# A change to a kernel

A Trainium2 kernel in raw Bass. Each change is traced through the code before it is run; then its result is given, and at the end why.

## The inputs

The reference program's inputs, by name, type and shape:

~~~text
x: float32 [4, 56, 56, 128]
L0_conv_ln1_w: float32 [128]
L0_conv_ln1_b: float32 [128]
L0_conv_w_qkv: float32 [128, 384]
L0_conv_b_qkv: float32 [384]
L0_conv_rpb: float32 [4, 49]
L0_conv_w_proj: float32 [128, 128]
L0_conv_b_proj: float32 [128]
L0_conv_ln2_w: float32 [128]
L0_conv_ln2_b: float32 [128]
L0_conv_w_fc1: float32 [128, 512]
L0_conv_b_fc1: float32 [512]
L0_conv_w_fc2: float32 [512, 128]
L0_conv_b_fc2: float32 [128]
L1_attn_Wq: float32 [128, 128]
L1_attn_bq: float32 [128]
L1_attn_Wk: float32 [128, 128]
L1_attn_bk: float32 [128]
L1_attn_Wv: float32 [128, 128]
L1_attn_bv: float32 [128]
L1_ffn_sigma: float32 [16]
L1_ffn_phi: float32 [4096, 16]
L1_ffn_M_u: float32 [4, 3, 128, 128]
L1_ffn_M_phi_plus: float32 [4, 16, 128, 128]
L1_ffn_M_phi_minus: float32 [4, 16, 128, 128]
L1_ffn_log_weights: float32 [4]
L1_ffn_gumbel: float32 [4]
~~~

## The kernel

This version passes the check below. Parts that the changes do not touch are left out, as marked.

~~~python
import concourse.bass as bass
from concourse import mybir
from concourse.alu_op_type import AluOpType as ALU
from contextlib import ExitStack
import numpy as np
F32 = mybir.dt.float32
BF16 = mybir.dt.bfloat16
I32 = mybir.dt.int32
ACT = mybir.ActivationFunctionType
NB, T, C, NH, HD = 4, 3136, 128, 4, 32
G = 98
TB = 112
NJ = 7
# ... lines 14 to 16 left out
SC = HD ** -0.5
BIG = 1.0e30
FC, NCH, SLOTS = 28, 28, 784
# ... lines 20 to 22 left out
NT = 49
LEAD = 11
class Chain:
    def __init__(self, sem):
        self.sem, self.n = sem, 0
    def tick(self, ins):
        self.n += 1
        ins.then_inc(self.sem, 1)
class Carver:
    def __init__(self, buf):
        self.buf, self.at = buf, 0
    def part(self, dims, parts=128):
        n = int(np.prod(dims))
        v = self.buf[0:parts, self.at:self.at + n]
        self.at += n
        if len(dims) == 2:
            return v.rearrange("p (a b) -> p a b", a=dims[0])
        if len(dims) == 3:
            return v.rearrange("p (a b c) -> p a b c", a=dims[0], b=dims[1])
        return v
def col_of(a):
    return a.rearrange("(p o) -> p o", o=1)
# ... lines 45 to 50 left out
    first, rest, fill = {}, {}, {}
    def put(at, firsts="", rests="", fills="", n=0, half=0):
# ... lines 53 to 84 left out
        a0 = LEAD + NT * b + 13 + 6 * NJ + 15
# ... lines 86 to 90 left out
        a1 = a0 + 3 + wait + (NJ, NJ, 4, 1)[b] * i
        put(a1 - (b == 3 and i > 0), rests="a_pre", n=g)
        put(a1, fills="a_apply", n=g)
# ... lines 94 to 100 left out
    for i, at in enumerate((7, 8, 10, 11, 12, 14)):
# ... lines 102 to 109 left out
        for half in range(2):
# ... lines 111 to 124 left out
        for half in range(2):
# ... lines 126 to 134 left out
    for at, (w, i) in enumerate(SPECTRUM_ORDER):
# ... lines 136 to 163 left out
    for x, at in ((2, 13), (3, 16), (6, 19), (7, 22), (0, 29)):
# ... lines 165 to 173 left out
        kept = tile((5, "keep"))
        order += tile((3, "inv")) + [x for x in kept if x not in done] + tile((7, "row")) + first.get(u, [])
        order += tile((4, "turn"), (3, "snorm"), (2, "prob"), (6, "out"), (3, "v_load"), (0, "scores"))
# ... lines 177 to 181 left out
        cut = next((i + 1 for i, (k, _) in enumerate(parts) if k in MIDDLE), 0)
# ... lines 183 to 189 left out
    at = {event: i for i, event in enumerate(order)}
    table, banks = {}, [(-1, None)] * 4
# ... lines 192 to 203 left out
class Front:
    def __init__(self, nc, ctx, D, S, chains):
        self.D, self.S = D, S
        self.dve_steps, self.pool_steps = chains["dve"], chains["pool"]
        self.order = order_ab()
        self.banks = bank_table(self.order)
        sb = lambda name, shape, dt=F32: ctx.enter_context(nc.sbuf_tensor(name, shape, dt))
# ... lines 211 to 218 left out
        self.ident = sb("ident", [128, 128])
# ... lines 220 to 230 left out
        self.half = z.part([4])
# ... lines 232 to 251 left out
        self.lg, self.tm, self.sg = w.part([8]), w.part([24]), w.part([4])
# ... lines 253 to 256 left out
        self.vf = A[0:64, 2864:3088]
# ... lines 258 to 261 left out
    def rows(self, g):
        return self.row(g).rearrange("j (m c) -> j m c", m=4)
# ... lines 264 to 266 left out
    def bank(self, e, k, n, f=0):
        i, free = self.banks[k, n, f]
        if free:
            e.wait_ge(self.S[free[0]], free[1])
        return self.psum[(0, 1, 5, 7)[i]]
# ... lines 272 to 278 left out
        S = self.S
# ... lines 280 to 410 left out
    def load_columns(self, e):
        S, D, col = self.S, self.D, self.col
        for i, a in enumerate((D["ln1_w"], D["ln1_b"])):
            e.dma_start(col[:, i:i + 1], col_of(a)).then_inc(S["d_first"], 16)
        e.dma_start(col[:, 2:4], D["b_qkv"][0:256].rearrange("(i p) -> p i", p=128), allow_slow_non_contiguous=True).then_inc(S["d_first"], 16)
        e.dma_start(self.rowb[:, 0, :], row_of(D["b_qkv"][256:384])).then_inc(S["d_bv"], 16)
# ... lines 417 to 422 stand in the diff
        S, col = self.S, self.col
        for k, n in self.order:
# ... lines 425 to 487 left out
            elif k == "m_xt":
# ... lines 489 to 493 left out
                e.activation(self.XTm, self.filled("m_turn", n)[:, 0:448], ACT.Identity, bias=col[:, 5:6],
                             scale=col[:, 4:5]).then_inc(S["xtm"], 1)
# ... lines 496 to 502 left out
            elif k == "c_xt":
                e.wait_ge(S["tc"], n + 1)
                if n >= 8:
# ... lines 506 to 513 stand in the diff
                if i == 0:
                    e.wait_ge(S["mturn"], c + 1)
# ... lines 516 to 519 left out
                src = self.filled("p_turn", c) if i == 0 else self.mr
                e.activation(self.mo[i][:, 0:wide], src[:, 0:wide], ACT.Copy).then_inc(S["cast"], 1)
            elif k == "p_root":
                for i in range(2):
# ... lines 524 to 537 stand in the diff
    def moments(self, v, k, n):
        ch, g, ms = self.dve_steps, n // 2, (2 * (n % 2), 2 * (n % 2) + 1)
# ... lines 540 to 555 left out
    def vector(self, v):
        S, ch = self.S, self.dve_steps
        for k, n in self.order:
# ... lines 559 to 670 left out
                v.tensor_tensor(self.dif, self.mp, self.mm, ALU.subtract).then_inc(S["mixed"], 1)
                v.wait_ge(S["mixed"], 10 * n + 9)
                v.tensor_tensor(self.mp, self.mp, self.mm, ALU.add).then_inc(S["mixed"], 1)
            elif k == "p_rest":
# ... lines 675 to 677 left out
                src = self.mr if i else self.filled("p_turn", c)
                v.tensor_tensor(self.mr[:, 0:wide], src[:, 0:wide], self.mo[i][:, 0:wide], ALU.subtract).then_inc(S["rest"], 1)
            elif k == "p_root":
# ... lines 681 to 687 stand in the diff
                    v.wait_ge(ch.sem, ch.n)
                    ch.tick(v.tensor_tensor(sg[:, 3:4], sg[:, 3:4], s, ALU.mult))
# ... lines 690 to 696 stand in the diff
                c, i = n // 3, n % 3
                cs = slice(224 * c, 224 * c + 224)
# ... lines 699 to 709 left out
    def pick(self, v):
        S, ch, w, lg, tm, mk = self.S, self.dve_steps, self.D["wsel"], self.lg, self.tm, self.mk
        z, y, eq, h = tm[:, 0:4], tm[:, 4:8], tm[:, 8:12], tm[:, 12:16]
        v.wait_ge(S["d_pick"], 16 * 7)
        ch.tick(v.tensor_tensor(z, lg[:, 0:4], lg[:, 4:8], ALU.add))
# ... lines 715 to 722 stand in the diff
        v.wait_ge(ch.sem, ch.n)
        ch.tick(v.reduce_max(tm[:, 16:17], y, mybir.AxisListType.X))
        v.wait_ge(ch.sem, ch.n)
# ... lines 726 to 742 left out
        S, w = self.S, self.D["wsel"]
        c, half, pair = n // 4, n // 2 % 2, n % 2
        wide = 1 if c == 8 and half else 2
        dst = (self.mp, self.mm)[half][:, 0:wide, :]
# ... lines 747 to 760 left out
        ch, mv, rs = self.pool_steps, self.mv[k][g % 2], self.rs[k][g % 2]
# ... lines 762 to 766 left out
        ins = q.tensor_tensor(rs, rs, self.half[0:TB, :], ALU.pow)
# ... lines 768 to 775 left out
        S, ch = self.S, self.pool_steps
# ... lines 777 to 848 left out
    def clear_columns(self, e, b, zero, done):
# ... lines 850 to 856 stand in the diff
            e.dma_start(self.wpr, D["w_proj"]).then_inc(S["d_rest"], 16)
            e.dma_start(self.wf1, D["w_fc1"]).then_inc(S["d_rest"], 16)
            e.dma_start(self.wf2, D["w_fc2"].rearrange("(i p) c -> p i c", p=128)).then_inc(S["d_rest"], 16)
# ... lines 860 to 863 left out
        zero, planes = self.PT[2], D["biasD"]
# ... lines 865 to 871 stand in the diff
        self.load_x(e, 0, 1, 2).then_inc(S["d_xb"], 16)
        e.wait_ge(S["d_big"], 16)
        e.wait_ge(S["cleared"], 5)
        for h in range(NH):
            dst = bass.AP(planes.tensor, h * 1456 + 42, [[183, 8], [14, 7], [1, 7]])
# ... lines 877 to 893 left out
        S, D = self.S, self.D
# ... lines 895 to 995 left out
FRONT_SIGNALS = ("""
# ... lines 997 to 1003 stand in the diff
SPECTRUM_PIECES = [(2, 3, 4, 0, 5, 1, 6, 7, 8, 9)] * (2 * NB)
SPECTRUM_ORDER = [(0, 0), (0, 1)] + [(w + (i < 2), i) for w in range(2 * NB) for i in SPECTRUM_PIECES[w]
                                     if w + (i < 2) < 2 * NB]
SPECTRUM_USE = {piece: i for i, piece in enumerate(SPECTRUM_ORDER)}
# ... lines 1008 to 1010 left out
    n, part = x // 2, x % 2
# ... lines 1012 to 1023 left out
class Spectrum:
    def __init__(self, D, S, front):
        self.D, self.S, self.f, self.pool_steps = D, S, front, front.pool_steps
# ... lines 1027 to 1031 left out
        self.spin = self.F[:, 1568:1574].rearrange("p (k a) -> p k a", a=2)
# ... lines 1033 to 1038 left out
        self.rev = w.part([G], G)
# ... lines 1040 to 1049 left out
        S = self.S
# ... lines 1051 to 1089 left out
        S = self.S
# ... lines 1091 to 1113 left out
        S = self.S
# ... lines 1115 to 1147 left out
    def sync(self, e, k, n):
        S, D = self.S, self.D
        if k == "f_rev":
# ... lines 1151 to 1157 stand in the diff
            b, mp = n // 2, n % 2
            rows = lambda x: D["Un"][b, 392 * x:392 * x + 392, 256 * mp:256 * mp + 256].rearrange("(a p) x -> p a x", p=G)
# ... lines 1160 to 1190 left out
class Filters:
    STAGES = 2 * NCH
    def __init__(self, nc, ctx, D, S, chains):
        self.D, self.S, self.pool_steps = D, S, chains["pool"]
        sb = lambda name, shape, dt=F32: ctx.enter_context(nc.sbuf_tensor(name, shape, dt))
        self.banks = D["banks"]
# ... lines 1197 to 1200 left out
        self.YS = sb("YS", [128, 14, 128])
# ... lines 1202 to 1223 left out
        at = 512 * (t % (8 if t < 32 else 4))
        return self.banks[:, at:at + 512].rearrange("p (e x) -> p e x", x=256)[:, :, 0:224]
    def tensor(self, e):
        S = self.S
        for k, s, i in self.order():
            P, half, par = s // 4, s // 2 % 2, s % 2
            if k == "filter":
# ... lines 1231 to 1243 left out
                for q in range(2):
                    M, V = self.M[:, par, 64 * half + 2 * i + q, :], self.V[P % 2][:, par, :]
# ... lines 1246 to 1252 left out
            elif k == "sums":
                gp, q = i // 2, (par, 2 + par)[i % 2]
                ch, bk = gp // 7, gp // 4
                p = self.banks[:, 2048 + 128 * gp:2176 + 128 * gp]
                if i == 0:
                    e.wait_ge(S["gm_act"], 16 * (s + 1))
                    e.wait_ge(S["gm_dve"], 16 * (s + 1))
                if s % 4 == 0 and i in (0, 14):
                    e.wait_ge(S["u7"], 2 * P + ch + 2 if s or i else 1)
# ... lines 1262 to 1268 stand in the diff
                    ins = e.matmul(p[32 * x:32 * x + 32, :], self.U7[(2 * P + ch) % 3][:, sl, 8 * (3 - q):8 * (3 - q) + 32],
                                   self.Gm[:, par, r:r + 2, :], start=par == 0 and i % 8 == 0,
# ... lines 1271 to 1280 left out
    def scalar(self, e):
        S = self.S
        for k, s, i in self.order():
# ... lines 1284 to 1305 stand in the diff
            q.wait_ge(S["d_once" if c == 1 else "d_ul"], 32 if c == 1 else 16 * max(c, 1))
            if c >= 3:
                q.wait_ge(S["sums"], 28 * (4 * ((c - 3) // 2) + 3) + 14 * ((c - 3) % 2 + 1))
            q.wait_ge(S[f"d_tw{c % 2}"], 16 * (c // 2 + 1))
            if c:
                q.wait_ge(S["u7"], c + 1)
            for s0, s1 in ((0, 12), (12, FC)) if c == 0 else ((0, FC),):
# ... lines 1313 to 1334 stand in the diff
        q.wait_ge(ch.sem, ch.n)
        q.tensor_tensor(spare, R, cc[1], ALU.mult)
        ch.tick(q.tensor_tensor(re, re, im, ALU.add))
        q.wait_ge(ch.sem, ch.n)
# ... lines 1339 to 1344 stand in the diff
            if k == "v_load":
                if c >= 2:
                    e.wait_ge(S["gmm"], 128 * (c - 1))
                load_spectra(e, D, S, c)
            elif k == "load":
                if c >= 2:
                    e.wait_ge(S["u7"], c)
                    load_twiddles(e, D, S, c)
# ... lines 1353 to 1391 stand in the diff
INVERSE_USES = [("two", 0), ("four", 0), ("two", 1), ("four", 1), ("straight", 0), ("crossed", 0), ("straight", 1), ("crossed", 1),
                ("two", 2), ("four", 2), ("straight", 2), ("crossed", 2), ("turn", 0)]
# ... lines 1394 to 1396 left out
INVERSE_ORDER = ("two0 four0 two1 four1 two2 four2 straight0 crossed0 straight1 crossed1 straight2 crossed2 " + " ".join(
    f"two{t} four{t} straight{t} crossed{t}" for t in range(3, 16))).split()
INVERSE_DONE = {use: INVERSE_ORDER.index(use[0] + str(use[1])) + 1 for use in INVERSE_USES if use[0] != "turn"}
class Inverse:
    def __init__(self, nc, ctx, D, S, chains):
# ... lines 1402 to 1424 stand in the diff
    def wait_bank(self, e, kind, t):
        i = INVERSE_USES.index((kind, t)) - 8
        if i >= 0:
            k, u = INVERSE_USES[i]
# ... lines 1429 to 1440 stand in the diff
        n, q = t // 2, t % 2
        p, x, cut = self.bank(kind, t), G * q, t < 2
        for c in range(2):
            table, k, s = {("straight", 0): (2, 1, 1), ("straight", 1): (1, 0, 0),
                           ("crossed", 0): (0, 1, 0), ("crossed", 1): (2, 0, 1)}[kind, c]
            for a in blocks:
                ins = e.matmul(p[:, 256 * c:256 * c + 256], self.ODT[:, table, a, x:x + G], self.BF[n % 2][:, k, s, a],
                               start=a == 0 and (c == 0 or not cut), stop=a == 1 and (c == 1 or not cut))
# ... lines 1449 to 1474 stand in the diff
            self.even(e, "four", t)
# ... lines 1476 to 1480 left out
            if t % 2 == 0:
                e.wait_ge(S["fixed"], 2 * n + 2)
                e.wait_ge(S["bf"], 4 * n + 4)
            self.wait_bank(e, "straight", t)
# ... lines 1485 to 1492 stand in the diff
    def scalar(self, e):
        S = self.S
# ... lines 1495 to 1508 left out
        S, w, n, q = self.S, self.D["wsel"], t // 2, t % 2
# ... lines 1510 to 1515 left out
    def turned(self, e, t):
        S, w, n, q = self.S, self.D["wsel"], t // 2, t % 2
        p = self.bank("turn", t)
        e.wait_ge(S["tmm"], t + 1)
        for x, k in ((0, 1), (1, 0)):
            at = 8 + 4 * k + 3 - q
            e.activation(self.RN[n % 3][:, k, 3 - q], p[:, 256 * x:256 * x + 256], ACT.Copy, scale=w[0:G, at:at + 1]
                         ).then_inc(S["turned"], 1)
    def keep_half(self, e, t):
        e.wait_ge(self.S["idft"], INVERSE_DONE["two", t])
        if t >= 2:
            e.wait_ge(self.S["gh"], 2 * (t - 2) + 2)
        e.activation(self.PB[t % 2][:, :], self.bank("two", t), ACT.Copy).then_inc(self.S["half"], 1)
# ... lines 1529 to 1586 stand in the diff
        v.wait_ge(S["idft"], INVERSE_DONE["four", t])
        v.tensor_tensor(gh[:, 0, :], pa, pb[:, :], ALU.add).then_inc(S["gh"], 1)
# ... lines 1589 to 1598 stand in the diff
        ch.tick(v.scalar_tensor_tensor(self.EO[:, 0], crossed, self.sin[:, q:q + 1], gh[:, 0, :], ALU.mult, ALU.add))
        v.wait_ge(ch.sem, ch.n - 1)
        v.scalar_tensor_tensor(sc[:, 1], crossed, self.cos[:, q:q + 1], self.EO[:, 1], ALU.mult, ALU.add).then_inc(S["rows"], 1)
# ... lines 1602 to 1635 stand in the diff
        q.wait_ge(S["d_t2b"], 48)
# ... lines 1637 to 1642 left out
        for name, count, rows in (("turned", 30, slice(0, 4, 3)), ("kept", 32, slice(1, 2)), ("turned", 32, slice(2, 3))):
# ... lines 1644 to 1649 left out
    def add_rows(self, q, n, rows):
        for k in range(2):
# ... lines 1652 to 1665 stand in the diff
    with ExitStack() as ctx:
        names = FRONT_SIGNALS + SPECTRUM_SIGNALS + FILTER_SIGNALS + INVERSE_SIGNALS
        S = {n: ctx.enter_context(nc.semaphore(n)) for n in names}
        chains = {n: Chain(ctx.enter_context(nc.semaphore(f"chain_{n}"))) for n in ("dve", "pool")}
        dr = lambda name, shape, dt=F32: nc.dram_tensor(name, shape, dt, kind="Internal").ap()
        banks = ctx.enter_context(nc.psum_tensor("banks", [128, 8 * 512], F32))
        zone = ctx.enter_context(nc.sbuf_tensor("zone", [128, 16384], F32))
        D = dict(x=x, ln1_w=ln1_w, ln1_b=ln1_b, w_qkv=w_qkv, b_qkv=b_qkv, rpb=rpb, w_proj=w_proj, b_proj=b_proj,
                 ln2_w=ln2_w, ln2_b=ln2_b, w_fc1=w_fc1, b_fc1=b_fc1, w_fc2=w_fc2, b_fc2=b_fc2,
                 Wq=Wq, bq=bq, Wk=Wk, bk=bk, Wv=Wv, bv=bv, sigma=sigma, phi=phi, M_u=M_u, M_pp=M_pp, M_pm=M_pm,
# ... lines 1676 to 1688 stand in the diff
        pe, act, dve, pool, sp = nc.tensor, nc.scalar, nc.vector, nc.gpsimd, nc.sync
# ... lines 1690 to 1713 left out
def tables():
# ... lines 1715 to 1722 left out
    spin = np.stack([np.cos(th(near, 1.0)), np.sin(th(near, 1.0)), -np.sin(th(near, 1.0))]).reshape(3, 2, 98).transpose(2, 0, 1)
# ... lines 1724 to 1731 left out
    fwd = np.concatenate([fev.transpose(3, 0, 1, 2, 4).reshape(98, 1568), spin.reshape(98, 6)], 1)
    jj = np.arange(784)[:, None].astype(float)
    fs = slots[None, :].astype(float)
    V = np.empty((784, 784, 2))
# ... lines 1736 to 1738 left out
    vdft = V.reshape(8, 98, 1568).transpose(1, 0, 2)
# ... lines 1740 to 1742 left out
    tw = np.stack([tc, ts, tci]).reshape(3, NCH, FC).transpose(1, 0, 2)
# ... lines 1744 to 1750 left out
    pair = 4.0 * np.arange(196)[:, None]
# ... lines 1752 to 1760 stand in the diff
    fwd, vdft, tw, inv = tables()
    ar = np.zeros((2, 6, NCH, 2, FC, 2), np.float32)
    ar[:, 0:3, :, 0, :, 0] = 1
# ... lines 1764 to 1773 stand in the diff
    import concourse.bacc as _bacc
# ... lines 1775 to 1779 left out
    for name, a in [(n, inputs[n]) for n in _INS] + list(consts.items()):
        a = _np.ascontiguousarray(a)
        arrays[f"in_{name}_dram"] = a
        args.append(nc.dram_tensor(f"in_{name}_dram", a.shape, _mybir.dt.from_np(a.dtype), kind="ExternalInput").ap())
    args.append(nc.dram_tensor("out_0_dram", (4, 56, 56, 128), _mybir.dt.float32, kind="ExternalOutput").ap())
# ... lines 1785 to 1787 left out
~~~

## The check

Each version is built for the chip and then run in the instruction-level simulator with its race detector on. The run must end, and the outputs must be finite and agree with the reference within bounds. A version can fail by a data race, a semaphore race, a deadlock, NaN or inf, wrong values, a read of memory that it has not written, or a refusal by the build. The simulator fills memory that was never written with NaN and refuses most reads of bytes that still belong to an earlier tile.

## Change 1, to the kernel above

~~~diff
--- before.py
+++ after.py
@@ -417,6 +417,7 @@
         for i, a in enumerate((D["ln2_w"], D["ln2_b"])):
             e.dma_start(col[:, 4 + i:5 + i], col_of(a)).then_inc(S["d_rest"], 16)
         e.dma_start(col[:, 6:10], D["b_fc1"].rearrange("(i p) -> p i", p=128), allow_slow_non_contiguous=True).then_inc(S["d_rest"], 16)
+        e.dma_start(D["wsel"][:, 16:17], col_of(D["c_id"][128])).then_inc(S["d_rest"], 16)
         for i, a in enumerate((D["b_proj"], D["b_fc2"], D["bq"], D["bk"], D["bv"])):
             e.dma_start(self.rowb[:, 1 + i, :], row_of(a)).then_inc(S["d_rest"], 16)
     def scalar(self, e):
@@ -506,8 +507,8 @@
                     e.wait_ge(S["app"], n - 7)
                 e.activation(self.XTa[n % 8], self.filled("m_cov", n, 1)[:, 0:448], ACT.Copy).then_inc(S["xta"], 1)
             elif k == "p_pick":
-                e.wait_ge(S["pz"], 1)
-                e.activation(self.tm[:, 4:8], self.tm[:, 0:4], ACT.Exp, accum_out=self.tm[:, 17:18]).then_inc(S["pexp"], 1)
+                e.wait_ge(S["pick_dve"], 1)
+                e.activation(self.tm[:, 4:8], self.tm[:, 0:4], ACT.Exp, accum_out=self.tm[:, 17:18]).then_inc(S["pick_act"], 1)
             elif k == "p_cast":
                 c, i = n // 3, n % 3
                 wide = 512 if c < 8 else 384
@@ -524,14 +525,14 @@
                     if i == 0:
                         e.wait_ge(S["d_pick"], 16 * 7)
                     else:
-                        e.wait_ge(S["root"], 1)
-                    e.activation(self.sg[:, i + 1:i + 2], self.sg[:, i:i + 1], ACT.Sqrt).then_inc(S["sqrt"], 1)
+                        e.wait_ge(S["pick_dve"], 2)
+                    e.activation(self.sg[:, i + 1:i + 2], self.sg[:, i:i + 1], ACT.Sqrt).then_inc(S["pick_act"], 1)
             elif k in ("f_dft", "f_part"):
                 self.spec.scalar(e, k, n)
             elif k == "p_vf":
                 e.wait_ge(S["vmul"], 2 * n + 2)
                 if n == 0:
-                    e.wait_ge(S["root"], 2)
+                    e.wait_ge(S["pick_dve"], 3)
                 else:
                     e.wait_ge(S["vcut"], n)
                 e.activation(self.vf, self.filled("p_vdft", 2 * n)[0:64, 0:224], ACT.Copy, scale=self.sg[0:64, 2:3]).then_inc(S["vf"], 1)
@@ -681,7 +682,7 @@
                 sg = self.sg
                 for i in range(2):
                     s, r = sg[:, i:i + 1], sg[:, i + 1:i + 2]
-                    v.wait_ge(S["sqrt"], i + 1)
+                    v.wait_ge(S["pick_act"], i + 2)
                     ch.tick(v.tensor_scalar(sg[:, 3:4], r, 1e-30, None, ALU.max))
                     v.wait_ge(ch.sem, ch.n)
                     ch.tick(v.reciprocal(sg[:, 3:4], sg[:, 3:4]))
@@ -690,7 +691,7 @@
                     v.wait_ge(ch.sem, ch.n)
                     ch.tick(v.tensor_tensor(r, r, sg[:, 3:4], ALU.add))
                     v.wait_ge(ch.sem, ch.n)
-                    v.tensor_scalar(r, r, 0.5, None, ALU.mult).then_inc(S["root"], 1)
+                    v.tensor_scalar(r, r, 0.5, None, ALU.mult).then_inc(S["pick_dve"], 1)
             elif k in ("f_turn", "f_fold", "f_rotate"):
                 self.spec.vector(v, k, n)
             elif k == "p_cut":
@@ -715,8 +716,8 @@
         v.wait_ge(ch.sem, ch.n)
         ch.tick(v.reduce_max(tm[:, 16:17], z, mybir.AxisListType.X))
         v.wait_ge(ch.sem, ch.n)
-        v.tensor_scalar(z, z, tm[:, 16:17], None, ALU.subtract).then_inc(S["pz"], 1)
-        v.wait_ge(S["pexp"], 1)
+        v.tensor_scalar(z, z, tm[:, 16:17], None, ALU.subtract).then_inc(S["pick_dve"], 1)
+        v.wait_ge(S["pick_act"], 1)
         ch.tick(v.reciprocal(tm[:, 18:19], tm[:, 17:18]))
         v.wait_ge(ch.sem, ch.n)
         ch.tick(v.tensor_scalar(y, y, tm[:, 18:19], None, ALU.mult))
@@ -850,7 +851,7 @@
         for c in (0, PW - 3):
             e.dma_start(self.D["Vd"][b, 3:PW - 3, c:c + 3, :].rearrange("r w c -> r (w c)"), zero[0:56, 0:384]
                         ).then_inc(done, 16)
-    n_rest = 16 * (2 + 1 + 5 + 3 + 3)
+    n_rest = 16 * (2 + 1 + 1 + 5 + 3 + 3)
     def setup(self, e, part):
         S, D = self.S, self.D
         if part == 3:
@@ -865,7 +866,7 @@
         e.dma_start(self.rp, bass.AP(D["rpb"].tensor, 0, [[49, NH], [0, 8], [1, 49]])).then_inc(S["d_rp"], 16)
         self.load_x(e, 0, 0, 1).then_inc(S["d_xa"], 16)
         e.dma_start(self.wqkv, D["w_qkv"]).then_inc(S["d_first"], 16)
-        e.dma_start(self.ident[:, :], D["c_id"]).then_inc(S["d_first"], 16)
+        e.dma_start(self.ident[:, :], D["c_id"][0:128]).then_inc(S["d_first"], 16)
         e.wait_ge(S["cleared"], 1)
         e.dma_start(planes.rearrange("h w r c -> (h w) (r c)"), self.biasN.rearrange("p j k -> p (j k)")[0:32, 0:182]
                     ).then_inc(S["d_big"], 16)
@@ -997,7 +998,7 @@
     cleared scores lmax prob inv pn turn keep pv orow
     tq xnq xtq qmm q kmm k vmm v proj x1 addp xnm addf tm xtm fc1 hid fc2 x2 xnc cov tc
     csum kv1 kvmm kvb kv2 kvsum kvs kvw xta app addkv t2 xnu rstd0 rstd1 rstd2 rstd3 var0 var1 var2 var3
-    pz pexp mixed mturn cast rest sqrt root vmul vf vcut
+    pick_dve pick_act mixed mturn cast rest vmul vf vcut
     d_rp d_xa d_xb d_x0 d_x1 d_x2 d_x3 d_first d_bv d_big d_rpb d_zero d_bias d_rest d_vs0 d_vs1 d_vc0 d_vc1 d_vc2 d_vc3
     d_t2 d_t2a d_t2b d_t2c d_un0 d_un1 d_pick d_phi d_ml0 d_ml1 d_ml2 d_ml3 d_mo0 d_mo1 d_mo2 d_vd0 d_vd1 d_vb d_ar
 """).split()
@@ -1151,7 +1152,7 @@
             e.wait_ge(S["d_t2"], 16 * 14)
             e.wait_ge(S["xnu"], 42)
             e.wait_ge(S["pv"], NB * NT)
-            e.dma_start(self.rev[:, :], D["c_rev"][:, 0, :]).then_inc(S["d_u0"], 16)
+            e.dma_start(self.rev[:, :], D["c_rev"]).then_inc(S["d_u0"], 16)
         elif k == "f_tables":
             e.dma_start(self.F, D["c_fwd"]).then_inc(S["d_once"], 16)
         elif k in ("f_load", "f_early"):
@@ -1262,7 +1263,7 @@
                 if s == 0 and i == 6:
                     e.wait_ge(S["u7"], 2)
                 if par == 0 and i % 8 == 0 and s >= 2:
-                    e.wait_ge(S["ys"], 4 * (s // 2 - 1) + bk + 1)
+                    e.wait_ge(S["ys_dve" if bk % 2 else "ys_act"], 2 * (s // 2 - 1) + bk // 2 + 1)
                 for x in range(4):
                     sl = 4 * (gp % 7) + x
                     r = 112 * (q // 2) + 56 * ch + 2 * sl
@@ -1284,22 +1285,34 @@
             if k == "filter" and i % 2 == 0:
                 dst, src = self.evict_filter(e, s, i)
                 e.activation(dst, src, ACT.Copy).then_inc(S["gm_act"], 1)
-            elif k == "sums" and s % 2 and i in (7, 15, 23, 27):
-                bk, n = i // 8, 2 if i == 27 else 4
-                e.wait_ge(S["sums"], 28 * s + i + 1)
-                if s >= 2:
-                    e.wait_ge(S["d_y"], 64 * (s // 2))
-                e.activation(self.YS[:, 4 * bk:4 * bk + n, :].rearrange("p g x -> p (g x)"),
-                             self.banks[:, 2048 + 512 * bk:2048 + 512 * bk + 128 * n], ACT.Copy).then_inc(S["ys"], 1)
+            elif k == "sums" and s % 2 and i in (7, 23):
+                dst, src = self.evict_sums(e, s, i)
+                e.activation(dst[:, :, 0:64], src[:, :, 0:64], ACT.Copy)
+                e.activation(dst[:, :, 64:128], src[:, :, 64:128], ACT.Copy, scale=self.D["wsel"][:, 16:17]).then_inc(S["ys_act"], 1)
+    def evict_sums(self, e, s, i):
+        S, bk, n = self.S, i // 8, 2 if i == 27 else 4
+        e.wait_ge(S["sums"], 28 * s + i + 1)
+        if s >= 2:
+            e.wait_ge(S["d_y"], stored(s // 2))
+        src = self.banks[:, 2048 + 512 * bk:2048 + 512 * bk + 128 * n].rearrange("p (g x) -> p g x", x=128)
+        return self.YS[:, 4 * bk:4 * bk + n], src
     def vector(self, v):
         S = self.S
+        v.wait_ge(S["d_rest"], Front.n_rest)
         for k, s, i in self.order():
             if k == "filter" and i % 2:
                 dst, src = self.evict_filter(v, s, i)
                 v.tensor_copy(dst, src).then_inc(S["gm_dve"], 1)
+            elif k == "sums" and s % 2 and i in (15, 27):
+                dst, src = self.evict_sums(v, s, i)
+                v.tensor_copy(dst[:, :, 0:64], src[:, :, 0:64])
+                v.tensor_scalar(dst[:, :, 64:128], src[:, :, 64:128], self.D["wsel"][:, 16:17], None, ALU.mult
+                                ).then_inc(S["ys_dve"], 1)
     def gpsimd(self, q):
         S, D = self.S, self.D
         for k, c, _ in self.order():
+            if k == "store" and c % 2:
+                self.add_up(q, c)
             if k != "load":
                 continue
             u, u7, w = D["UL1" if c == 1 else "UL"], self.U7[c % 3], D["TW"][c % 2]
@@ -1313,22 +1326,25 @@
                 self.planes(q, c, u[:, :, s0:s1], u7[:, s0:s1], w[:, :, s0:s1], s1 - s0)
     def planes(self, q, c, u, u7, w, n):
         S, ch = self.S, self.pool_steps
-        a = u7.rearrange("d s (m r b) -> d s m r b", m=7, r=2)[:, :, 0:3]
+        a, x7 = (u7.rearrange("d s (m b r) -> d s m r b", m=7, r=2)[:, :, i:j] for i, j in ((0, 3), (3, 7)))
         s4 = u.rearrange("d b s (m r) -> d s m r b", m=4, r=2)
         cc = [w[:, i, :].rearrange("d (s m o) -> d s m o", m=1, o=1).broadcast_to([128, n, 3, 4]) for i in range(3)]
         src, spare = s4, s4[:, :, 1:4, 0]
-        same, got = u7[:, :, 24:56].rearrange("d s (x b) -> d s x b", b=4), u.rearrange("d b s x -> d s x b")
-        if c < NCH // 2:
-            q.tensor_copy(same, got)
-        else:
-            src = same.rearrange("d s (m r) b -> d s m r b", r=2)
-            q.tensor_tensor(same[:, 0:n:2], got[:, 0:n:2], got[:, 1:n:2], ALU.add)
-            ch.tick(q.tensor_tensor(same[:, 1:n:2], got[:, 0:n:2], got[:, 1:n:2], ALU.subtract))
+        for r in range(2):
+            to, of = x7[:, :, :, r], s4[:, :, :, r]
+            if c < NCH // 2:
+                q.tensor_copy(to, of)
+            else:
+                src = x7
+                q.tensor_tensor(to[:, 0:n:2], of[:, 0:n:2], of[:, 1:n:2], ALU.add)
+                ch.tick(q.tensor_tensor(to[:, 1:n:2], of[:, 0:n:2], of[:, 1:n:2], ALU.subtract))
+        if c >= NCH // 2:
             q.wait_ge(ch.sem, ch.n)
-            if c == NCH // 2:
-                q.tensor_copy(same[:, 0], got[:, 0])
-                ch.tick(q.tensor_scalar(same[:, 1], got[:, 1], -1.0, None, ALU.mult))
-                q.wait_ge(ch.sem, ch.n)
+        if c == NCH // 2:
+            for r in range(2):
+                q.tensor_copy(x7[:, 0, :, r], s4[:, 0, :, r])
+                ch.tick(q.tensor_scalar(x7[:, 1, :, r], s4[:, 1, :, r], -1.0, None, ALU.mult))
+            q.wait_ge(ch.sem, ch.n)
         R, I, re, im = src[:, :, 1:4, 0], src[:, :, 1:4, 1], a[:, :, :, 0], a[:, :, :, 1]
         q.tensor_tensor(im, I, cc[1], ALU.mult)
         ch.tick(q.tensor_tensor(re, R, cc[0], ALU.mult))
@@ -1339,6 +1355,22 @@
         ch.tick(q.tensor_tensor(im, I, cc[2], ALU.mult))
         q.wait_ge(ch.sem, ch.n)
         q.tensor_tensor(im, im, spare, ALU.subtract).then_inc(S["u7"], 1)
+    def add_up(self, q, c):
+        S, D, P = self.S, self.D, c // 2
+        q.wait_ge(S["d_y"], stored(c + 1))
+        lo, hi = ADDED[P:P + 2]
+        if c == NCH - 1:
+            for i, count in ((0, 128), (1, 160), (2, 160)):
+                q.wait_ge(S[f"d_late{i}"], count)
+        pieces = 2 if c == NCH - 1 else PIECES
+        rows = 16 * (hi - lo) // pieces
+        for i in range(pieces):
+            if P or i:
+                q.wait_ge(S["d_ya"], 16 * (PIECES * P + i))
+            at = 16 * lo + rows * i
+            first = 16 if at == 0 else 0
+            q.dma_start(D["Yd"][at + first:at + rows], D["Zd"][at + first:at + rows], accum_op=ALU.add, max_dma_last_dim=4096
+                        ).then_inc(S["d_ya"], 16)
     def sync(self, e):
         S, D = self.S, self.D
         for k, c, _ in self.order():
@@ -1353,39 +1385,59 @@
                 if c:
                     load_rows(e, D, S, c)
             elif k == "store":
-                e.wait_ge(S["ys"], 4 * c + 4)
+                e.wait_ge(S["ys_act"], 2 * c + 2)
+                e.wait_ge(S["ys_dve"], 2 * c + 2)
                 P, half = c // 2, c % 2
-                for x in range(4):
-                    e.dma_start(D["Yd"][56 * P:56 * P + 56].rearrange("(g s) r h x -> s r g h x", s=4)[x, :, :, half, :],
-                                self.YS[32 * x:32 * x + 32, :, :]).then_inc(S["d_y"], 16)
+                to, up = (D[y][896 * P:896 * P + 896, half].rearrange("(g i) x -> i g x", i=64) for y in ("Yd", "Zd"))
+                e.dma_start(to, self.YS[0:128:2]).then_inc(S["d_y"], 16)
+                for k in range(2):
+                    e.dma_start(up[:, :, 64 - 64 * k:128 - 64 * k], self.YS[1:128:2, :, 64 * k:64 * k + 64]
+                                ).then_inc(S["d_y"], 16)
+                if P == 0:
+                    e.wait_ge(S["d_y"], stored(c) + 48)
+                    e.dma_start(D["Yd"][0:16, half, 64:128], self.YS[1:32:2, 0, 64:128]).then_inc(S["d_y"], 16)
             elif k == "inverse":
                 e.wait_ge(S["gmm"], 32 * (Filters.STAGES - 3 + c))
                 if c < 2:
-                    e.dma_start(D["IV"][c], D["c_inv"][:, (0, 784)[c]:(784, 2750)[c]]).then_inc(S["d_iv"], 16)
+                    e.dma_start(D["IV"][c], D["c_inv"][:, (0, 784)[c]:(784, 2848)[c]]).then_inc(S["d_iv"], 16)
                 elif c == 2:
-                    e.wait_ge(S["d_y"], 64 * (NCH // 2))
+                    e.wait_ge(S["d_ya"], added(NCH // 4))
                     load_half(e, D, S, 0, 0)
                 else:
-                    e.wait_ge(S["d_y"], 64 * (NCH - 2))
+                    e.wait_ge(S["d_ya"], added(NCH // 2 - 1))
                     for a in range(4, 8):
-                        load_y(e, D, D["YL0"], a, 0, 0, 0, (G, G, 70, 70)[a - 4]).then_inc(S["d_late0"], 16)
+                        load_y(e, D, D["YL0"], a, 0, 0, 0, (G, G, 64, 64)[a - 4]).then_inc(S["d_late0"], 16)
                     e.wait_ge(S["sums"], 28 * (Filters.STAGES - 1))
-                    e.dma_start(D["rev"], D["c_rev"]).then_inc(S["d_rev"], 16)
                     load_half(e, D, S, 1, 0)
+                    load_half(e, D, S, 2, 0)
         e.wait_ge(S["d_late0"], 64)
-        e.wait_ge(S["d_y"], 64 * NCH)
-        for a in range(6, 8):
-            load_y(e, D, D["YL0"], a, 0, 0, 70, G).then_inc(S["d_late0"], 16)
-        load_half(e, D, S, 1, 1)
-FILTER_SIGNALS = "gmm gm_act gm_dve u7 sums ys d_m0 d_m1 d_m2 d_m3 d_v0 d_v1 d_tw0 d_tw1 d_ul d_y d_early0 d_early1 d_late0 d_late1 d_iv d_rev".split()
+        e.wait_ge(S["d_y"], stored(NCH))
+        for n in range(3):
+            if n:
+                load_half(e, D, S, n, 1)
+            for a in range(6, 8):
+                if n == 0:
+                    load_y(e, D, D["YL0"], a, 0, 0, 64, G).then_inc(S["d_late0"], 16)
+                load_rest(e, D, n, a).then_inc(S[f"d_late{n}"], 16)
+FILTER_SIGNALS = "gmm gm_act gm_dve u7 sums ys_act ys_dve d_m0 d_m1 d_m2 d_m3 d_v0 d_v1 d_tw0 d_tw1 d_ul d_y d_ya d_early0 d_early1 d_early2 d_late0 d_late1 d_late2 d_iv".split()
 def load_y(e, D, yl, a, b, pp, p0=0, p1=G):
     first, step = (G * a, 1) if a < 4 else (392 + 196 * (a // 2 - 2) + a % 2, 2)
-    rows = D["Yd"][first + step * p0:first + step * (p1 - 1) + 1:step]
-    src = rows.rearrange("s (p r b) h x -> s b p r (h x)", r=2, b=4)[:, b, 2 * pp:2 * pp + 2]
-    return e.dma_start(yl[a // 4][p0:p1, 1024 * (a % 4):1024 * (a % 4) + 1024].rearrange("s (p r x) -> s p r x", p=2, r=2), src)
+    rows = D["Yd"].rearrange("(s p b) h x -> s b p (h x)", p=4, b=NB)[first + step * p0:first + step * (p1 - 1) + 1:step]
+    src = rows[:, b, 2 * pp:2 * pp + 2]
+    return e.dma_start(yl[a // 4][p0:p1, 512 * (a % 4):512 * (a % 4) + 512].rearrange("s (p x) -> s p x", p=2), src)
+def stored(c):
+    return 64 * min(c, 2) + 48 * max(c - 2, 0)
+PIECES = 8
+ADDED = [56 * P for P in range(NCH // 2 - 1)] + [716, SLOTS]
+def added(P):
+    return 16 * PIECES * P
 def load_half(e, D, S, n, h):
     for a in range(4 * h, 4 * h + 4):
-        load_y(e, D, D[f"YL{n % 2}"], a, n // 2, n % 2).then_inc(S[f"d_{('early', 'late')[h]}{n % 2}"], 16)
+        load_y(e, D, D[f"YL{n % 3}"], a, n // 2, n % 2).then_inc(S[f"d_{('early', 'late')[h]}{n % 3}"], 16)
+def load_rest(e, D, n, a):
+    first = 392 + 196 + a % 2
+    src = D["Zd"].rearrange("(s p b) h x -> s b p (h x)", p=4, b=NB)[first + 2 * 64:first + 2 * 97 + 1:2, n // 2, 2 * (n % 2):2 * (n % 2) + 2]
+    return e.dma_start(D["ZL"][n][64:G, 512 * (a - 6):512 * (a - 6) + 512].rearrange("s (p x) -> s p x", p=2), src)
 def out_rows(A, n, k):
     b, pp = n // 2, n % 2
     return A[b, 392 * k:392 * k + 392, 256 * pp:256 * pp + 256].rearrange("(a p) x -> p a x", p=G)
@@ -1402,23 +1454,24 @@
         self.D, self.S, self.steps = D, S, chains["dve"]
         sb = lambda name, shape, dt=F32: ctx.enter_context(nc.sbuf_tensor(name, shape, dt))
         self.psum = D["psum"]
-        yl1 = sb("YL1", [G, 8192])
-        D["YL1"] = [yl1[:, 0:4096], yl1[:, 4096:8192]]
-        self.YL = [D["YL0"], D["YL1"]]
-        self.YC = [sb("YC0", [G, 2, 8, 2, 128])]
-        D["rev"] = sb("rev2", [G, 2, G])[:, :, :]
-        self.YC.append(sb("YC1", [G, 2, 8, 2, 128]))
+        for i in (1, 2):
+            yl = sb(f"YL{i}", [G, 4096])
+            D[f"YL{i}"] = [yl[:, 0:2048], yl[:, 2048:4096]]
+        self.YL = [D["YL0"], D["YL1"], D["YL2"]]
+        self.ZL = D["ZL"] = [sb(f"ZL{i}", [G, 1024]) for i in range(3)]
         self.RN = [sb(f"RN{i}", [G, 2, 4, 256]) for i in range(3)]
         self.PB = [sb(f"PB{i}", [G, 512]) for i in range(2)]
         self.GH = [sb(f"GH{i}", [G, 2, 512]) for i in range(2)]
         self.EO = sb("EO", [G, 2, 512])
-        self.SC = [sb(f"SC{i}", [G, 2, 2, 256]) for i in range(3)]
+        self.SC = sb("SC", [G, 2, 2, 256])
+        self.DF = [sb(f"DF{i}", [G, 2, 256]) for i in range(3)]
         self.NT = [sb(f"NT{i}", [G, 2, 256]) for i in range(2)]
         self.BF = D["BF"]
         early, late = D["IV"]
         self.EVT = [t.rearrange("p (a x) -> p a x", a=4) for t in (early, late[:, 0:784])]
         self.ODT = late[:, 784:1960].rearrange("p (i a x) -> p i a x", i=3, a=2)
         self.cos, self.sin, self.neg = (late[:, at:at + 2] for at in (1960, 1962, 1964))
+        self.rev = late[:, 1966:2064]
         self.out = D["out"].rearrange("b h w c -> b (h w c)").rearrange("b (j x) -> b j x", x=512)
     def bank(self, kind, t):
         return self.psum[INVERSE_USES.index((kind, t)) % 8][0:G, :]
@@ -1429,12 +1482,14 @@
             name, n = {"two": ("half", u + 1), "four": ("gh", 2 * u + 2), "crossed": ("rows", 2 * u + 1),
                        "straight": ("rows", 2 * u + 2), "turn": ("turned", 2 * u + 2)}[k]
             e.wait_ge(self.S[name], n)
+    def part(self, n, a):
+        return self.YL[n % 3][a // 4][:, 512 * (a % 4):512 * (a % 4) + 512].rearrange("p (x k e) -> p k x e", k=2, e=64)
     def even(self, e, kind, t):
         n, q = t // 2, t % 2
         p, x, lo = self.bank(kind, t), G * q, 2 if kind == "two" else 0
         for c in range(2):
             for a in (lo, lo + 1):
-                ins = e.matmul(p[:, 256 * c:256 * c + 256], self.EVT[c][:, a, x:x + G], self.YC[n % 2][:, c, a],
+                ins = e.matmul(p[:, 256 * c:256 * c + 256], self.EVT[c][:, a, x:x + G], self.part(n, a)[:, c],
                                start=a == lo, stop=a == lo + 1)
         ins.then_inc(self.S["idft"], 1)
     def odd(self, e, kind, t, blocks):
@@ -1449,26 +1504,26 @@
         return ins
     def turn(self, e, t):
         self.wait_bank(e, "turn", t)
-        e.wait_ge(self.S["rows"], 2 * t + 2)
-        for c in range(2):
-            ins = e.matmul(self.bank("turn", t), self.D["rev"][:, c, :], self.SC[t % 3][:, :, c, :], start=c == 0, stop=c == 1)
-        ins.then_inc(self.S["tmm"], 1)
+        e.wait_ge(self.S["tdif"], t + 1)
+        e.matmul(self.bank("turn", t), self.rev, self.DF[t % 3].rearrange("p a x -> p (a x)"), start=True, stop=True
+                 ).then_inc(self.S["tmm"], 1)
     def tensor(self, e):
         S = self.S
         e.wait_ge(S["d_iv"], 32)
-        e.wait_ge(S["yc"], 1)
+        e.wait_ge(S["d_early0"], 64)
         for t in range(2):
             self.even(e, "two", t)
             self.even(e, "four", t)
         e.wait_ge(S["fixed"], 2)
-        e.wait_ge(S["ys"], 4 * NCH)
+        e.wait_ge(S["ys_act"], 2 * NCH)
+        e.wait_ge(S["ys_dve"], 2 * NCH)
         for t in range(2):
             self.odd(e, "straight", t, (0,))
             self.odd(e, "crossed", t, (0,))
         for t in range(2, 16):
             n = t // 2
             if t % 2 == 0:
-                e.wait_ge(S["yc"], 2 * n + 2 if n > 1 else 2)
+                e.wait_ge(S[f"d_early{n % 3}"], 64 * (n // 3 + 1))
             self.wait_bank(e, "two", t)
             self.even(e, "two", t)
             self.wait_bank(e, "four", t)
@@ -1485,8 +1540,6 @@
             self.odd(e, "straight", t, (0, 1)).then_inc(S["idft"], 1)
             self.wait_bank(e, "crossed", t)
             self.odd(e, "crossed", t, (0, 1)).then_inc(S["idft"], 1)
-            if t == 2:
-                e.wait_ge(S["d_rev"], 16)
             self.turn(e, t - 2)
         self.turn(e, 14)
         self.turn(e, 15)
@@ -1529,58 +1582,26 @@
     def fix(self, e, n):
         e.wait_ge(self.S["bf"], 4 * n + 2)
         for s in range(2):
-            e.activation(self.BF[n % 2][0:1, :, s, 0, :], self.YC[n % 2][0:1, :, 4 + s].rearrange("p k q x -> p k (q x)"),
+            e.activation(self.BF[n % 2][0:1, :, s, 0, :].rearrange("p k (x e) -> p k x e", e=64), self.part(n, 4 + s)[0:1],
                          ACT.Copy).then_inc(self.S["fixed"], 1)
-    def combine(self, v, n, h, k, a0=0, a1=4):
-        S = self.S
-        yl = self.YL[n % 2][h].rearrange("p (n r h k e) -> p n r h k e", n=8, r=2, h=2, k=2)[:, 2 * a0:2 * a1]
-        yc = self.YC[n % 2].rearrange("p k a q (h e) -> p k (a q) h e", h=2)
-        hs, op = slice(8 * h + 2 * a0, 8 * h + 2 * a1), (ALU.subtract, ALU.add)[k]
-        ins = v.tensor_tensor(yc[:, k, hs], yl[:, :, 0, :, k], yl[:, :, 1, :, 1 - k], op)
-        if h == 0:
-            self.steps.tick(ins)
-            v.wait_ge(self.steps.sem, self.steps.n)
-            ins = v.tensor_copy(yc[0:1, k, 0:2], yl[0:1, 0:2, k, :, k])
-        return ins
-    def combine_early(self, v, n):
-        S = self.S
-        v.wait_ge(S[f"d_early{n % 2}"], 64 * (n // 2 + 1))
-        if n == 0:
-            v.wait_ge(S["sums"], 28 * (Filters.STAGES - 1))
-        elif n == 1:
-            v.wait_ge(S["sums"], 28 * Filters.STAGES)
-        elif n >= 2:
-            v.wait_ge(S["idft"], INVERSE_DONE["four", 2 * n - 3])
-        self.combine(v, n, 0, 0)
-        self.combine(v, n, 0, 1).then_inc(S["yc"], 1)
-    def combine_late(self, v, n):
-        S = self.S
-        v.wait_ge(S[f"d_late{n % 2}"], (64 if n % 2 else 96) + 64 * (n // 2))
-        if n >= 2:
-            v.wait_ge(S["fixed"], 2 * (n - 2) + 2)
-        self.combine(v, n, 1, 0)
-        self.combine(v, n, 1, 1).then_inc(S["yc"], 1)
     def butterfly(self, v, n, a):
-        yc, bf = self.YC[n % 2].rearrange("p k a q x -> p k a (q x)"), self.BF[n % 2]
-        plus, minus = yc[:, :, 4 + 2 * a], yc[:, :, 5 + 2 * a]
+        S, ch = self.S, self.steps
+        s, d = (self.BF[n % 2][:, :, i, a, :].rearrange("p k (x e) -> p k x e", e=64) for i in range(2))
+        plus, minus = self.part(n, 4 + 2 * a), self.part(n, 5 + 2 * a)
+        v.wait_ge(S[f"d_late{n % 3}"], self.loaded(n, a))
         if n < 2:
-            v.wait_ge(self.S["gmm"], 32 * (Filters.STAGES - 2))
+            v.wait_ge(S["gmm"], 32 * Filters.STAGES)
         elif a == 0:
-            v.wait_ge(self.S["idft"], INVERSE_DONE["crossed", 2 * n - 3])
-        v.tensor_tensor(bf[:, :, 0, a, :], plus, minus, ALU.add).then_inc(self.S["bf"], 1)
-        v.tensor_tensor(bf[:, :, 1, a, :], minus, plus, ALU.subtract).then_inc(self.S["bf"], 1)
-    def first_blocks(self, v, a):
-        S = self.S
-        v.wait_ge(S["d_late0"], (64, 96)[a])
-        self.steps.tick(self.combine(v, 0, 1, 0, 2 * a, 2 * a + 2))
-        ins = self.combine(v, 0, 1, 1, 2 * a, 2 * a + 2)
-        if a == 0:
-            self.steps.tick(ins)
-        else:
-            ins.then_inc(S["yc"], 1)
-            v.wait_ge(S["yc"], 3)
-        v.wait_ge(self.steps.sem, self.steps.n)
-        self.butterfly(v, 0, a)
+            v.wait_ge(S["idft"], INVERSE_DONE["crossed", 2 * n - 3])
+        if n < 3 and a:
+            yl = self.YL[n][1][64:G, 1024:2048]
+            ch.tick(v.tensor_tensor(yl, yl, self.ZL[n][64:G, :], ALU.add))
+            v.wait_ge(ch.sem, ch.n)
+        v.tensor_tensor(s, plus, minus, ALU.add).then_inc(S["bf"], 1)
+        v.tensor_tensor(d, minus, plus, ALU.subtract).then_inc(S["bf"], 1)
+    @staticmethod
+    def loaded(n, a):
+        return 64 if n == 0 and a == 0 else (128, 96, 96)[n % 3] + 64 * (n // 3)
     def outer(self, v, t):
         S, pb, pa, gh = self.S, self.PB[t % 2], self.bank("four", t), self.GH[t % 2]
         v.wait_ge(S["half"], t + 1)
@@ -1589,10 +1610,10 @@
         v.tensor_tensor(gh[:, 1, :], pa, pb[:, :], ALU.subtract).then_inc(S["gh"], 1)
     def whole(self, v, t):
         S, ch, q, gh = self.S, self.steps, t % 2, self.GH[t % 2]
-        sc, straight, crossed = self.SC[t % 3].rearrange("p a c x -> p a (c x)"), self.bank("straight", t), self.bank("crossed", t)
+        sc, straight, crossed = self.SC.rearrange("p a c x -> p a (c x)"), self.bank("straight", t), self.bank("crossed", t)
         v.wait_ge(S["gh"], 2 * t + 2)
-        if t >= 3:
-            v.wait_ge(S["tmm"], t - 2)
+        if t:
+            v.wait_ge(S["tsum"], t)
         v.wait_ge(S["idft"], INVERSE_DONE["straight", t])
         ch.tick(v.scalar_tensor_tensor(self.EO[:, 1], straight, self.neg[:, q:q + 1], gh[:, 1, :], ALU.mult, ALU.add))
         v.wait_ge(S["idft"], INVERSE_DONE["crossed", t])
@@ -1602,34 +1623,25 @@
         v.wait_ge(ch.sem, ch.n)
         v.scalar_tensor_tensor(sc[:, 0], straight, self.cos[:, q:q + 1], self.EO[:, 0], ALU.mult, ALU.add).then_inc(S["rows"], 1)
         v.wait_ge(S["rows"], 2 * t + 2)
+        if t >= 3:
+            v.wait_ge(S["tmm"], t - 2)
+        v.tensor_tensor(self.DF[t % 3][:, :, :], self.SC[:, :, 0, :], self.SC[:, :, 1, :], ALU.subtract).then_inc(S["tdif"], 1)
         if t >= 2:
             v.wait_ge(S["kept"], 2 * t - 2)
-        v.tensor_tensor(self.NT[t % 2][:, :, :], self.SC[t % 3][:, :, 0, :], self.SC[t % 3][:, :, 1, :], ALU.add).then_inc(S["tsum"], 1)
+        v.tensor_tensor(self.NT[t % 2][:, :, :], self.SC[:, :, 0, :], self.SC[:, :, 1, :], ALU.add).then_inc(S["tsum"], 1)
     def vector(self, v):
-        S = self.S
-        self.combine_early(v, 0)
-        self.first_blocks(v, 0)
-        self.combine_early(v, 1)
+        self.butterfly(v, 0, 0)
         self.outer(v, 0)
         self.outer(v, 1)
-        self.first_blocks(v, 1)
-        self.combine_late(v, 1)
-        v.wait_ge(S["yc"], 4)
+        self.butterfly(v, 0, 1)
         for a in range(2):
             self.butterfly(v, 1, a)
         for t in range(1, 17):
             self.whole(v, t - 1)
             if 2 <= t < 16:
                 self.outer(v, t)
-            if t < 14:
-                n = t // 2 + 1 + t % 2
-                if t % 2 and n < 8:
-                    self.combine_late(v, n)
-                    v.wait_ge(S["yc"], 2 * n + 1)
-                    self.butterfly(v, n, 0)
-                elif t % 2 == 0:
-                    self.combine_early(v, n)
-                    self.butterfly(v, n, 1)
+            if t < 13:
+                self.butterfly(v, t // 2 + 1 + t % 2, 1 - t % 2)
     def gpsimd(self, q):
         S = self.S
         q.wait_ge(S["d_t2a"], 64)
@@ -1652,14 +1664,16 @@
             q.dma_start(out_rows(self.out, n, k)[:, rows], self.RN[n % 3][:, k, rows], accum_op=ALU.add).then_inc(self.S[f"d_o{n % 3}"], 16)
     def sync(self, e):
         S, D = self.S, self.D
-        for n, h, combined in ((2, 0, 1), (2, 1, 3), (3, 0, 2), (3, 1, 4)):
-            e.wait_ge(S["yc"], combined)
-            load_half(e, D, S, n, h)
-        for n in range(4, 8):
-            for h in (1, 0):
-                e.wait_ge(S["yc"], 2 * (n - 2) + 2 - h)
-                load_half(e, D, S, n, h)
-INVERSE_SIGNALS = "yc idft half gh bf fixed rows tsum tmm turned kept d_o0 d_o1 d_o2".split()
+        for n in range(3, 8):
+            e.wait_ge(S["idft"], INVERSE_DONE["four", 2 * n - 5])
+            load_half(e, D, S, n, 0)
+            e.wait_ge(S["idft"], INVERSE_DONE["crossed", 2 * n - 5])
+            e.wait_ge(S["bf"], 4 * (n - 3) + 4)
+            e.wait_ge(S["fixed"], 2 * (n - 3) + 2)
+            if n == 3:
+                e.wait_ge(S["d_ya"], added(NCH // 2 - 1) + 32)
+            load_half(e, D, S, n, 1)
+INVERSE_SIGNALS = "idft half gh bf fixed rows tdif tsum tmm turned kept d_o0 d_o1 d_o2".split()
 def program(nc, x, ln1_w, ln1_b, w_qkv, b_qkv, rpb, w_proj, b_proj, ln2_w, ln2_b, w_fc1, b_fc1, w_fc2, b_fc2,
             Wq, bq, Wk, bk, Wv, bv, sigma, phi, M_u, M_pp, M_pm, log_w, gumbel,
             c_id, c_fwd, c_vdft, c_tw, c_inv, c_ar, c_msk, c_rev, out):
@@ -1676,13 +1690,13 @@
                  log_w=log_w, gumbel=gumbel, c_id=c_id, c_fwd=c_fwd, c_vdft=c_vdft, c_tw=c_tw, c_inv=c_inv,
                  c_ar=c_ar, c_msk=c_msk, c_rev=c_rev, out=out, zone=zone,
                  Vd=dr("Vd", [NB, PW, PW, C]), biasD=dr("biasD", [NH, 8, 13, 14]), T2=out.rearrange("b h w c -> b (h w c)").rearrange("b (s x) -> b s x", x=512),
-                 Un=dr("Un", [NB, SLOTS, 512]), Ud=dr("Ud", [128, NB, SLOTS * 8]), Yd=dr("Yd", [SLOTS, 32, 2, 128]),
+                 Un=dr("Un", [NB, SLOTS, 512]), Ud=dr("Ud", [128, NB, SLOTS * 8]), Yd=dr("Yd", [16 * SLOTS, 2, 128]), Zd=dr("Zd", [16 * SLOTS, 2, 128]),
                  Mbf=dr("Mbf", [2, 3, 16, 16384], BF16), MUd=dr("MUd", [3, 3, 16384], BF16),
                  VbD=dr("VbD", [2, 2, KT, NCH, 56], BF16), psum=[banks[:, 512 * i:512 * i + 512] for i in range(8)],
                  wsel=ctx.enter_context(nc.sbuf_tensor("wsel", [128, 24], F32)),
-                 IV=[zone[0:G, 0:784], zone[0:G, 8192:10158]],
-                 BF=[zone[0:G, at:at + 2048].rearrange("p (k s a x) -> p k s a x", k=2, s=2, a=2) for at in (1024, 10240)],
-                 YL0=[zone[0:G, 4096:8192], zone[0:G, 12288:16384]], banks=banks)
+                 IV=[zone[0:G, 0:784], zone[0:G, 8192:10256]],
+                 BF=[zone[0:G, at:at + 2048].rearrange("p (k s a x) -> p k s a x", k=2, s=2, a=2) for at in (1024, 14336)],
+                 YL0=[zone[0:G, 4096:6144], zone[0:G, 12288:14336]], banks=banks)
         D["V"] = [ctx.enter_context(nc.sbuf_tensor(f"V{i}", [KT, 2, 224], BF16)) for i in range(2)]
         D["TW"] = [ctx.enter_context(nc.sbuf_tensor(f"TW{i}", [128, 3, FC], F32)) for i in range(2)]
         D["UL"] = ctx.enter_context(nc.sbuf_tensor("UL", [128, NB, FC, 8], F32))
@@ -1752,9 +1766,10 @@
     last = pair.copy()
     last[0, 0] = 784.0
     C1, C2 = wc * np.cos(th(jr, ev)), -wc * np.sin(th(jr, evi))
+    C2[0] *= -1.0
     OC, OS = 2.0 / NP_ * np.cos(th(jr, pair)), 2.0 / NP_ * np.sin(th(jr, last))
     rows = lambda a: a.reshape(-1, 98, 196).transpose(1, 0, 2).reshape(98, -1)
-    inv = np.concatenate([rows(C1), rows(C2), rows(-OC), rows(OC), rows(OS), spin[:, 0], spin[:, 1], spin[:, 2]], 1)
+    inv = np.concatenate([rows(C1), rows(C2), rows(-OC), rows(OC), rows(OS), spin[:, 0], spin[:, 1], spin[:, 2], np.eye(98)[::-1]], 1)
     f = lambda a: np.ascontiguousarray(a, dtype=np.float32)
     return f(fwd), f(vdft), f(tw), f(inv)
 def shape_constants():
@@ -1764,10 +1779,10 @@
     ar[:, 0:3, 0, 0, 0, 1] = 1
     ar[0, 3:6, :, 1, :, 0] = 1
     ar[0, 3:6, 0, 1, 0, 1] = 1
-    rev = np.eye(G, dtype=np.float32)[::-1]
     msk = np.array([[1.0 if J < 8 >> i else 0.0 for J in range(8)] for i in range(4)], np.float32)
-    return {"c_id": np.eye(128, dtype=np.float32), "c_fwd": fwd, "c_vdft": vdft, "c_tw": tw, "c_inv": inv,
-            "c_ar": ar.reshape(2, 6, NCH, 2, 56).transpose(0, 3, 1, 2, 4), "c_msk": msk, "c_rev": np.stack([rev, -rev], 1)}
+    sign = np.where(np.arange(128) % 2, -1.0, 1.0).astype(np.float32)
+    return {"c_id": np.concatenate([np.eye(128, dtype=np.float32), sign[None, :]], 0), "c_fwd": fwd, "c_vdft": vdft, "c_tw": tw, "c_inv": inv,
+            "c_ar": ar.reshape(2, 6, NCH, 2, 56).transpose(0, 3, 1, 2, 4), "c_msk": msk, "c_rev": np.eye(G, dtype=np.float32)[::-1]}
 _INS = ['x', 'L0_conv_ln1_w', 'L0_conv_ln1_b', 'L0_conv_w_qkv', 'L0_conv_b_qkv', 'L0_conv_rpb', 'L0_conv_w_proj', 'L0_conv_b_proj', 'L0_conv_ln2_w', 'L0_conv_ln2_b', 'L0_conv_w_fc1', 'L0_conv_b_fc1', 'L0_conv_w_fc2', 'L0_conv_b_fc2', 'L1_attn_Wq', 'L1_attn_bq', 'L1_attn_Wk', 'L1_attn_bk', 'L1_attn_Wv', 'L1_attn_bv', 'L1_ffn_sigma', 'L1_ffn_phi', 'L1_ffn_M_u', 'L1_ffn_M_phi_plus', 'L1_ffn_M_phi_minus', 'L1_ffn_log_weights', 'L1_ffn_gumbel']
 def kernel(**inputs):
     import numpy as _np
~~~

### Trace

1. Hunks in order.
   - Front: new `D["wsel"][:, 16:17]` load on `d_rest`, with `n_rest` raised by 16; `pz/pexp/sqrt/root` become `pick_dve/pick_act`; `c_id` gains row 128; `rev` loads from a 2-D `c_rev`.
   - Filters, sums: `ys` splits into `ys_act`/`ys_dve`; eviction of banks 4 to 7 is shared by ACT and DVE, with a sign scale.
   - Filters, Pool: `planes` writes U7 as (m b r); new `add_up` accumulates `Zd` into `Yd`, on `d_ya`.
   - Filters, sync: stores are de-interleaved into `Yd` and `Zd`; loads go to three `YL` and three `ZL` buffers, on `d_early0..2` and `d_late0..2`.
   - Inverse: `YC`, `yc` and `combine` go; `DF` and `tdif` come; `rev` moves into `IV[1]`; zone offsets move; row 0 of `C2` changes sign.

2. `pick_dve` and `pick_act`. The vector gives z (1), root 0 (2), root 1 (3). The scalar gives exp (1), sqrt 0 (2), sqrt 1 (3). The waits are 1 for exp, `i + 2` for root i, 2 for sqrt 1 and 3 for `p_vf`. These agree if `p_pick` precedes `p_root`; the order list is left out. `f_rev` takes `c_rev` whole, now [98, 98], into a [98, 98] tile: shapes agree.

3. The sign column. `wsel` is [128, 24]. The inverse's printed `turned` reads columns `8 + 4 * k + 3 - q`, that is 8 to 15, so 16 is separate. DVE waits `Front.n_rest`, whose terms 2+1+1+5+3+3 include the new DMA. The scalar's own wait on `d_rest` is in lines left out. A [128, 1] pointer scale with PSUM input is legal on both engines.

4. Eviction counts. ACT takes i = 7 and 23 (bk 0, 2), DVE takes 15 and 27 (bk 1, 3). For pair c-1 the marks are 2(c-1)+1 and 2(c-1)+2 on each semaphore, which equals `2 * (s // 2 - 1) + bk // 2 + 1`. The first half carries no increment, but the second, later in the same FIFO, does. The store waits 2c+2 on both. This agrees.

5. Layout. `sums` puts row 32x + 8p + 2b + r into YS. `YS[0:128:2]` gives i = 16x + 4p + b, and `(g i)` with i = 64 gives 64g + 16x + 4p + b = 16·(4g + x) + 4p + b, the order `load_y` undoes with `(s p b)`. Odd rows' upper half is negated and goes to columns 0:64 of `Zd`, the lower half to 64:128. So Yd + Zd is y00 − y11 and y01 + y10, as the removed `combine` made. Slot 0 takes −y11 in its second half, is skipped by `first = 16`, and `C2[0] *= -1.0` restores the sign. Values agree.

6. `d_y`. `stored(c)` is 64 for each of c = 0, 1 and 48 after: three DMAs, and a fourth when `P == 0`. Could store c+1 help meet `stored(c + 1)` early? Its YS data need evictions that themselves wait `stored(c + 1)`, so no.

7. `add_up` ranges. `ADDED` has 15 entries: 0, 56, ..., 672, 716, 784. P = 0 adds slots 0 to 55 in 8 pieces of 112 rows. P = 6 adds 336 to 391. P = 12 adds 672 to 715 in 8 pieces of 88 rows. P = 13 adds 716 to 783 in 2 pieces of 544 rows. Each piece waits for the previous one, so accumulates never overlap; the Trainium skill's DMA page asks for exactly that wait on accumulating DMAs. After P = 12, `d_ya` is 13·128 = 1664; the two last pieces bring it to 1696.

8. Reads against the adds. The c = 2 inverse load waits `added(7)`, slots below 392, and blocks a = 0..3 read 0 to 391. The next load waits 1664 and reads blocks 6 and 7 only up to 589 + 2·63 = 715. Slots 716 to 783 are read raw for n = 0, 1, 2 and completed with `ZL`; from n = 3 they must be read after P = 13's add. So P = 13 must wait for raw loads, and n = 3 must wait for P = 13. Question: do the two waits agree with the counts?

9. Counts available to P = 13, which waits `(0, 128), (1, 160), (2, 160)`.
   - `d_late0`: four `load_y` of 16 (64), then in the tail two `load_y` and two `load_rest` (64): 128. Met.
   - `d_late1`: in the tail, n = 1: `load_half(e, D, S, 1, 1)` adds 4·16 = 64, two `load_rest` add 32: 96.
   - `d_late2`: likewise 96.
   The calls `load_half(e, D, S, 1, 0)` and `load_half(e, D, S, 2, 0)` have h = 0 and increment `d_early1` and `d_early2`, not the late ones.
   The butterfly's own table, `(128, 96, 96)[n % 3] + 64 * (n // 3)`, confirms 96. So 160 is short by 64 unless a later load supplies it.

10. The next increment of `d_late1` is `load_half(e, D, S, 4, 1)` in `Inverse.sync`, since 4 % 3 = 1. On the same sync queue it stands after n = 3, where `if n == 3: e.wait_ge(S["d_ya"], added(NCH // 2 - 1) + 32)` demands 1696. `d_ya` stands at 1664, and the missing 32 come only from P = 13's two pieces, which Pool issues after `d_late1` reaches 160. Sync waits for Pool, and Pool waits for sync. Could an unseen increment of `d_late1` break this? The removed `combine_late` counted n = 1 as 64 in all, from one `load_half`, so the passing code has no hidden extra. If Pool never reached `add_up(27)`, `d_ya` would still stop at 1664 and sync would still wait. The cycle closes on every schedule.

11. Remaining places. Zone: `IV[1]` ends at 10256, `YL0` late is 12288:14336, `BF[1]` is 14336:16384; no overlap, and `IV[1]`'s 2064 columns equal 2848 − 784. `DF[t % 3]` is rewritten after `tmm >= t - 2`; `SC` is reused after `tsum >= t`, whose add follows `tdif` on the same vector queue. `rev` at 1966:2064 arrives under `d_iv`. `x7` slices have four dimensions at most. SBUF shrinks: the two 16 KiB `YC` tiles go, against three 4 KiB `ZL`, three 2 KiB `DF` and smaller YL and SC. None of these fails earlier.

12. Weighing. The only certain fault is the count 160 against 96 on `d_late1` and `d_late2`, met after the filters end. Pool halts in `add_up(27)`, sync halts at n = 3, and the tensor engine then starves on the n = 3 data. The forecast is a deadlock; a lesser doubt is the unseen order and waits of step 2 and step 3.

Verdict before the run: it deadlocks (chance of passing: 4 in 100).

### Result

The version deadlocked.

~~~text
DeadlockException: Deadlock detected!
simulate(): machine quiescent with 42 timeline(s) still parked — deadlock:
  core 0 I-39334: parked on SemWait { wait: SyncWait { sync_type: semaphore, id: 236, ant_name: Some("d_late1"), wait_mode: sem_ge_imm, wait_value: Some(160), wait_reg: None }, receive_overhead_ns: 8 }
  core 0 I-39770: parked on SemWait { wait: SyncWait { sync_type: semaphore, id: 244, ant_name: Some("rows"), wait_mode: sem_ge_imm, wait_value: Some(8), wait_reg: None }, receive_overhead_ns: 29 }
  core 0 I-40081: parked on SemWait { wait: SyncWait { sync_type: semaphore, id: 246, ant_name: Some("tsum"), wait_mode: sem_ge_imm, wait_value: Some(4), wait_reg: None }, receive_overhead_ns: 8 }
[cut]
~~~

## Trying a fix

Steps 9 and 10 found this fault: the first parked wait, `d_late1` at 160, is Pool's in `add_up(27)`, where only 96 can arrive. The waits `rows` 8 and `tsum` 4 are starved followers: `whole(3)` stands behind `butterfly(3, 0)`, without data. The message is cut there.

~~~diff
--- before.py
+++ after.py
@@ -1361,5 +1361,5 @@
         lo, hi = ADDED[P:P + 2]
         if c == NCH - 1:
-            for i, count in ((0, 128), (1, 160), (2, 160)):
+            for i, count in ((0, 128), (1, 96), (2, 96)):
                 q.wait_ge(S[f"d_late{i}"], count)
         pieces = 2 if c == NCH - 1 else PIECES
~~~

With 96, Pool still waits for all six DMAs of `d_late1` and of `d_late2`, so the raw reads of slots 716 to 783 precede the last add; its two pieces then bring `d_ya` to 1696 and free sync. Later increments of both semaphores follow that wait, so no count can be reached early. No tile grows. The remaining risk is a second fault in the inverse from n = 3 on, which the deadlock hid, or wrong values. Chance of passing: 80 in 100.

The patched version passed the check.

The pass confirms that six DMAs on each of `d_late1` and `d_late2` meet Pool's waits and that the inverse then ends within bounds; the patched version was not run on a chip. The patch cures the fault: 96 counts all the raw loads of n = 1 and n = 2, so no order is lost and none is added. It gives up no part of the change, and `loaded` already used these counts.

## Why change 1 failed

The rule comes from the code: a wait must not count increments that themselves depend on what follows it. Before the change no accumulate touched `Yd`, so Pool's filter code waited directly on no load of the inverse, and the loads in `Inverse.sync` waited directly only on `yc`, which the vector gave. A chip would hang too, since the same waits cannot be met there; not run.

The trace in hindsight. The forecast was right. Steps 9 and 10 decided it, and the repaired count passed.

Step 3 is false in "columns `8 + 4 * k + 3 - q`, that is 8 to 15": with k and q each 0 or 1 they are 10, 11, 14 and 15; column 16 is still apart.

Step 7 overreaches in "asks for exactly that wait": the page asks for it between accesses of the same bytes, and the pieces of `add_up` are disjoint. The waits of P = 0 to 12 are met all the same, and `d_ya` comes to 1664. The step is also false in giving P = 0 slot 0 and eight pieces of 112 rows: `first = 16` skips slot 0, as step 5 says, so the first piece has 96 rows.

Step 11 is false in "smaller YL" as a saving: one tile of 8192 columns becomes two of 4096, the same total. The space still shrinks through `YC` and `SC`.

Step 12 is false in "the tensor engine then starves on the n = 3 data": the vector does, at `butterfly(3, 0)`; the tensor engine stops by t = 5 at the latest, since `turn(3)` needs `tdif` 4 from `whole(3)`.

Steps 2 and 3 left the pick order and the scalar's `d_rest` wait to omitted lines; the patched version passes the simulator with both unchanged.

To carry over. When work is redistributed over several semaphores, recount each wait from the increments that can arrive without it, here 64 + 32 on `d_late1`, and check whether the next increment waits on work behind that very wait.
